# A change to a kernel

A Trainium2 kernel in raw Bass. Each change is traced through the code before it is run; then its result is given, and at the end why.

## The inputs

From the reference program:

~~~python
kernel_name = 'mk_adj_preln_d2_adj_64_eb52b3'
_drawn_inputs = setup_inputs
def setup_inputs(seed: int = 0):
    np.random.seed(seed)
    _w = jnp.asarray
    def _rec_inputs():
        import jax
        import jax.numpy as jnp
        _gk = jax.random.key(seed)
        x = -0.006082 + 1.001 * jax.random.normal(jax.random.fold_in(_gk, 1), (128, 128, 64), jnp.float32)
        _a = jax.random.bernoulli(jax.random.fold_in(_gk, 2), 0.0625, (128, 128, 128))
        _a = jnp.logical_or(_a, jnp.swapaxes(_a, -1, -2))
        _a = jnp.logical_or(_a, jnp.eye(128, dtype=bool))
        _af = _a.astype(jnp.float32)
        _af = _af * jax.random.uniform(jax.random.fold_in(_gk, 3), (128, 128, 128), jnp.float32, 0.05, 4.42607)
        adj = _af
        return x, adj
    x, adj = _rec_inputs()
    def _L0_gnn_setup():
        import jax, jax.numpy as jnp
        import numpy as np
        key = jax.random.key(seed)
        ks = jax.random.split(key, 6)
        B, N, F, H, O = (2, 512, 64, 192, 64)
        x = jax.random.normal(ks[0], (B, N, F), dtype=jnp.float32)
        adj = jax.random.normal(ks[1], (B, N, N), dtype=jnp.float32)
        W1 = jax.random.normal(ks[2], (2 * F, H), dtype=jnp.float32) * (1.0 / np.sqrt(2 * F))
        b1 = jax.random.normal(ks[3], (H,), dtype=jnp.float32) * 0.02
        W2 = jax.random.normal(ks[4], (H, O), dtype=jnp.float32) * (1.0 / np.sqrt(H))
        b2 = jax.random.normal(ks[5], (O,), dtype=jnp.float32) * 0.02
        return {'x': x, 'adj': adj, 'W1': W1, 'b1': b1, 'W2': W2, 'b2': b2}
    _L0_gnn_all = _L0_gnn_setup()
    _L0_gnn_in = {k: v for k, v in _L0_gnn_all.items() if k in ('W1', 'b1', 'W2', 'b2', )}
    del _L0_gnn_all
    def _L1_gnn_setup():
        import jax, jax.numpy as jnp
        import numpy as np
        B, N, F_IN, F_OUT = (32, 2048, 64, 64)
        key = jax.random.key(seed)
        k1, k2, k3 = jax.random.split(key, 3)
        vertices = jax.random.normal(k1, (B, N, F_IN), dtype=jnp.float32)
        g_mat = jax.random.uniform(k2, (B, N, N), dtype=jnp.float32)
        W = jax.random.normal(k3, (F_OUT, F_IN), dtype=jnp.float32) * (1.0 / np.sqrt(F_IN))
        return {'vertices': vertices, 'g_mat': g_mat, 'W': W}
    _L1_gnn_all = _L1_gnn_setup()
    _L1_gnn_in = {k: v for k, v in _L1_gnn_all.items() if k in ('W', )}
    del _L1_gnn_all
    return {
        "x": x,
        "adj": adj,
        "L0_gnn_W1": _L0_gnn_in["W1"],
        "L0_gnn_b1": _L0_gnn_in["b1"],
        "L0_gnn_W2": _L0_gnn_in["W2"],
        "L0_gnn_b2": _L0_gnn_in["b2"],
        "L1_gnn_W": _L1_gnn_in["W"],
    }
def setup_inputs(seed=0):
    import zlib
    import numpy as np
    out = dict(_drawn_inputs(seed))
    spreads = {}
    factors = {}
    for name, (base, spread) in spreads.items():
        noise = np.random.default_rng([zlib.crc32(name.encode()), seed]).standard_normal(out[name].shape)
        drawn = base * np.exp(spread * noise) if base else spread * noise
        out[name] = jnp.asarray(drawn.astype(out[name].dtype))
    for name, factor in factors.items():
        out[name] = (out[name] * factor).astype(out[name].dtype)
    return out
~~~

## The kernel

This version passes the check below. Parts that the changes do not touch are left out, as marked.

~~~python
from contextlib import ExitStack
import concourse.bass as bass
from concourse import mybir
F32 = mybir.dt.float32
F16 = mybir.dt.float16
I32 = mybir.dt.int32
ALU = mybir.AluOpType
ACT = mybir.ActivationFunctionType
AX_X = mybir.AxisListType.X
EPS = 1e-5
SLOTS = 4
BANKS = 2
PER_BANK = SLOTS // BANKS
ROW_SLOTS = 3
RING = 3
REGULAR = 4
CHUNKS = REGULAR + 1
COVERED = REGULAR * SLOTS
PARTS = 8
GROUP = 2
QUAD = 4
HOT_RING = 6
BODY = 12
STORE = 4
def gnn_kernel(nc, x, adjT, W1a, W1b, b1, W2, b2, W3T, CONSTS, out):
    N, B, F = x.shape
    H = W1a.shape[1]
    O = W2.shape[1]
    H2 = H - N
    ROW = PER_BANK * H
    PER_PART = B // PARTS
    QUADS = PER_PART // QUAD
    GROUPS = PARTS // GROUP
    LOOPED = (N - COVERED) // SLOTS
    RECIPROCAL = 4096 // (2 * ROW_SLOTS) + 1
    assert N == 128 and 2 * F == N and B == N and F == O and N < H <= 256 and ROW <= 512 and 2 * H + 2 * O <= 512 and 4 * N <= 512
    assert BODY % 2 == 0 and CHUNKS * BODY % RING == 0 and REGULAR * BODY // 2 % HOT_RING == 0 and HOT_RING == REGULAR + 2 and ROW_SLOTS <= SLOTS and PER_BANK * H <= 512 and QUADS + 2 <= RING * BANKS
    with ExitStack() as ctx:
        def sb(name, shape, dt=F32):
            return ctx.enter_context(nc.sbuf_tensor(name, shape, dt))
        def sem(name):
            return ctx.enter_context(nc.semaphore(name))
        x_all = sb("x_all", [N, B, F])
        adj_all = sb("adj_all", [N, B, N])
        mask_all = sb("mask_all", [N, B, N], F16)
        code_kj = mask_all
        code_jk = sb("code_jk", [N, B, N], F16)
        w_parts = sb("w_parts", [N, 2, 3 * H], F16)
        w2a = sb("w2a", [N, O])
        w2b = sb("w2b", [H2, O])
        w3t = sb("w3t", [F, O])
        b2_rows = sb("b2_rows", [N, O])
        consts = sb("consts", [N, 3, N])
        before, ident, count = consts[:, 0, :], consts[:, 1, :], consts[:, 2, :]
        loop_codes = sb("loop_codes", [N, SLOTS])
        to_scale = sb("to_scale", [N, 4])
        to_scale_i = to_scale[:, :].bitcast(I32)
        ones_row = sb("ones_row", [1, N])
        ident_h = sb("ident_h", [N, N], F16)
        count_h = sb("count_h", [N, N], F16)
        ones_h = sb("ones_h", [N, N], F16)
        count_off = sb("count_off", [1, N], F16)
        ones = sb("ones", [N, N])
        half_power = sb("half_power", [N, 1])
        rstd1 = sb("rstd1", [N, B])
        shift1 = sb("shift1", [N, B])
        deg = sb("deg", [N, B])
        all_fit = sb("all_fit", [1, 1])
        any_loops = sb("any_loops", [1, 1], I32)
        loops = sb("loops", [1, 2, B], I32)
        first_row = sb("first_row", [N, B])
        end_row = sb("end_row", [N, B])
        first_code = sb("first_code", [N, B], F16)
        spare = sb("spare", [N, B])
# ... lines 75 to 77 left out
        P = sb("P", [N, 2, H])
        PQ = sb("PQ", [N, 2, 2, 2 * H], F16)
# ... lines 80 to 88 left out
        owned = scratch[:, 15 * B:16 * B]
        upto = scratch[:, 16 * B:17 * B]
        w_pq = scratch[:, 6 * B:6 * B + 3 * H]
        w1b = scratch[:, 19 * B:19 * B + H]
        coder = scratch[:, 21 * B:22 * B].bitcast(F16)[:, 0:N]
        mom = sb("mom", [N, 4, B])
        onehot_row = sb("onehot_row", [N, SLOTS, N], F16)
        from_first = sb("from_first", [N, N], F16)
        owner = sb("owner", [N, 2, N], F16)
        ownerT = sb("ownerT", [N, 2, N])
        code_row = sb("code_row", [N, N], F16)
        start = sb("start", [N, PER_BANK, H])
        acc = sb("acc", [N, 2, BANKS, ROW])
        relu_row = sb("relu_row", [N, ROW_SLOTS, H])
        sums_T = sb("sums_T", [N, 3, N])
        hmT, aggT = sums_T[:, 0:2, :], sums_T[0:F, 2, :]
        bias = sb("bias", [N, F])
        stats2 = sb("stats2", [N, 6])
        mv = sb("mv", [N, 2, 2])
        ve2 = sb("ve2", [N, 1])
        neg2 = sb("neg2", [N, 2])
        rstd2 = sb("rstd2", [N, 2])
        shift2 = sb("shift2", [N, 2])
        h2 = sb("h2", [N, 2, F])
        ring = ctx.enter_context(nc.psum_tensor("ring", [N, RING, BANKS, 512], F32))
        prep = ctx.enter_context(nc.psum_tensor("prep", [N, 512], F32))
        post = ctx.enter_context(nc.psum_tensor("post", [N, 512], F32))
        slots = [ring[:, k, :, :].rearrange("p a (s w) -> p a s w", s=PER_BANK)[:, :, :, 0:H] for k in range(RING)]
# ... lines 117 to 119 left out
        pq_ps, out1_ps, out2_ps = prep[:, 0:2 * H], prep[:, 2 * H:2 * H + O], prep[:, 2 * H + O:2 * H + 2 * O]
        sums_T_ps = post[:, 0:3 * N].rearrange("p (k n) -> p k n", k=3)
        h1T_ps = post[:, 3 * N:4 * N]
        code_row_ps, ownerT_ps = post[:, 0:N], post[:, N:2 * N]
# ... lines 124 to 128 left out
        weights_ready = sem("weights_ready")
# ... lines 130 to 160 left out
        rows_summed = sem("rows_summed")
        rows_ready = sem("rows_ready")
        onehot_row_ready = sem("onehot_row_ready")
        seeded = sem("seeded")
        gathered = sem("gathered")
        summed = sem("summed")
        relu_row_ready = sem("relu_row_ready")
        onehot_loop_ready = sem("onehot_loop_ready")
        loop_codes_ready = sem("loop_codes_ready")
        loop_seeded = sem("loop_seeded")
        loop_gathered = sem("loop_gathered")
        loop_summed = sem("loop_summed")
        half_ready = sem("half_ready")
        hm_ready = sem("hm_ready")
        half_row_ready = sem("half_row_ready")
        hm_row_ready = sem("hm_row_ready")
        sums_T_ready = sem("sums_T_ready")
        bias_ready = sem("bias_ready")
        xb_ready = sem("xb_ready")
        x1_ready = sem("x1_ready")
        stats2_ready = sem("stats2_ready")
        mv_ready = sem("mv_ready")
        ve2_ready = sem("ve2_ready")
        rstd2_ready = sem("rstd2_ready")
        neg2_ready = sem("neg2_ready")
        norm2_ready = sem("norm2_ready")
# ... lines 187 to 189 left out
        HOT_AT = ((0, 1, 2, 4), (1, 2, 3, 4))
        HEAD, TAIL = 3, 4
        LATE = PARTS - 1
        def lead(step, lo=-HEAD, hi=0):
            for b in range(lo, hi):
                step(b, b % BODY)
        def load_any(eng):
            eng.wait_ge(any_loops_ready, 1)
            return eng.snap(eng.value_load(any_loops[0:1, 0:1], min_val=0, max_val=1))
# ... lines 199 to 213 left out
        def exists(b):
            return not isinstance(b, int) or 0 <= b < B
        def place(u, i):
            return (CHUNKS * u + i) % RING
        def hot_place(pair, i):
            return (REGULAR * pair + i) % HOT_RING
        def load(eng, which, b):
            return eng.value_load(loops[0:1, which, bass.ds(b, 1)], min_val=0,
                                  max_val=LOOPED * (1 if which else B))
# ... lines 223 to 225 left out
        def wait_apart(eng, semaphore, value):
            if not isinstance(value, int):
                eng.reg_mov(until[eng.engine], value)
                eng.wait_ge(weights_ready, 1)
                value = until[eng.engine]
            eng.wait_ge(semaphore, value)
        block = ctx.enter_context(nc.Block())
        @block.sync
        def _(sp):
            sp.dma_start(consts[:, :, :], CONSTS).then_inc(consts_in, 16)
            for g in range(PARTS):
                b = slice(g * PER_PART, (g + 1) * PER_PART)
                sp.dma_start(adj_all[:, b, :], adjT[:, b, :]).then_inc(adj_in[g], 16)
                sp.dma_start(x_all[:, b, :], x[:, b, :]).then_inc(x_in[g], 16)
            with sp.Fori(0, B // STORE) as t:
                sp.wait_ge(y_ready, t * STORE + STORE)
                b = bass.ds(t * STORE, STORE)
                sp.dma_start(out[:, b, :], x_all[:, b, :]).then_inc(stored, 16)
            sp.wait_ge(stored, 16 * B // STORE)
        @block.tensor
        def _(pe):
            def codes(g):
                pe.wait_ge(mask_ready, g + 1)
                for q in range(QUADS):
                    quad = g * QUADS + q
                    later = not isinstance(g, int) or g > 0
                    if later:
                        pe.wait_ge(code_kj_ready, quad - QUADS + 1)
                    nc.tensor.matmul(bank[q], coder, mask_all[:, bass.ds(QUAD * quad, QUAD), :], start=True, stop=True)
                    if q >= 2 or later:
                        if isinstance(g, int) and quad - 2 >= LATE * QUADS:
                            pe.wait_ge(late_codes_ready, quad - 2 - LATE * QUADS + 1)
                        else:
                            pe.wait_ge(code_jk_ready, quad - 2 + 1)
                    for i in range(QUAD):
                        mask = mask_all[:, QUAD * quad + i, :]
                        last = nc.tensor.matmul(bank[QUADS + q % 2][:, i * N:(i + 1) * N], mask, coder, start=True, stop=True)
                    last.then_inc(codes_summed, 1)
# ... lines 264 to 266 left out
            nc.tensor.matmul(post[0:1, 0:N], to_scale[:, 0:1], ident, start=True,
                             stop=True).then_inc(largest_seen, 1)
            pe.wait_ge(largest_ready, 2)
            nc.tensor.matmul(post[:, N:N + 1], ones_row[:, :], to_scale[0:1, 1:2], start=True, stop=True).then_inc(largest_seen, 1)
            with pe.Fori(2, LATE) as g:
                codes(g)
            pe.wait_ge(weights_ready, 2)
            def slot(to, s):
                return slots[to][:, s // PER_BANK, s % PER_BANK, :]
            def gather(dst, parts, hot):
                for s, to in enumerate(dst):
                    for part in range(2):
                        last = nc.tensor.matmul(to, hot(s), parts[:, part, H:2 * H], start=False, stop=(part == 1),
                                                skip_group_check=True)
                return last
            def step(b, u, looped=False):
                main = exists(b)
                parts = PQ[:, u % 2]
                for i in range(CHUNKS):
                    if main:
                        if i == 0:
                            pe.wait_ge(pq_ready, b + 1)
                        if i < REGULAR:
                            if u % 2 == 0:
                                pe.wait_ge(onehot_ready, b * (REGULAR // 2) + i + 1)
                            dst = [slot(place(u, i), s) for s in range(SLOTS)]
                            hot = lambda s: onehot[:, hot_place(u // 2, i), s, u % 2, :]
                            pe.wait_ge(seeded, b * REGULAR + i + 1)
                        else:
                            pe.wait_ge(p_part_ready, b + 1)
                            pe.wait_ge(summed, b * REGULAR + 2)
                            dst = [row_slots[place(u, i)][:, s, :] for s in range(ROW_SLOTS)]
                            for bank_ in range(BANKS):
# ... lines 300 to 304 left out
                            pe.wait_ge(onehot_row_ready, b + 1)
                            hot = lambda s: onehot_row[:, s, :]
                        gather(dst, parts, hot).then_inc(gathered, 1)
                    if i == 0 and main:
                        pe.wait_ge(owner_ready, b + 1)
                        if exists(b - 2):
                            pe.wait_ge(sums_T_ready, b - 1)
                        else:
                            pe.wait_ge(h1T_ready, b + 2)
                        own = owner[:, u % 2, :]
                        nc.tensor.matmul(code_row_ps, code_jk[:, b, :], own, start=True, stop=False)
                        nc.tensor.matmul(code_row_ps, first_code[:, bass.ds(b, 1)].broadcast_to([N, N]), own, start=False, stop=False)
                        nc.tensor.matmul(code_row_ps, ones_h[0:1, :], count_off[:, :], start=False, stop=True)
                        nc.tensor.matmul(ownerT_ps, own, ident_h[:, :], start=True, stop=True).then_inc(rows_summed, 1)
                    if i == 1:
                        if exists(b - 5):
                            pe.wait_ge(y_ready, b - 4)
                        elif exists(b - 3):
                            pe.wait_ge(x1_ready, b - 2)
                        elif exists(b):
                            pe.wait_ge(pq_ready, b + 1)
                        if exists(b + 1):
                            pe.wait_ge(h1T_ready, b + 2)
                            for part in range(2):
                                nc.tensor.matmul(pq_ps, h1T[:, :], w_parts[:, part, 0:2 * H], start=(part == 0), stop=False,
                                                 skip_group_check=True)
                            last = nc.tensor.matmul(pq_ps[:, 0:H], ones_h[:, :], w_parts[:, 0, 2 * H:3 * H], start=False, stop=True,
                                                    skip_group_check=True)
                        if exists(b - 2):
                            pe.wait_ge(sums_T_ready, b - 1)
                            nc.tensor.matmul(out1_ps, hmT[:, 0, :], w2a[:, :], start=True, stop=False)
                            last = nc.tensor.matmul(out1_ps, hmT[0:H2, 1, :], w2b[:, :], start=False, stop=True)
                        if exists(b - 4):
                            pe.wait_ge(sums_T_ready, b - 1)
                            last = nc.tensor.matmul(out2_ps, aggT[:, :], w3t[:, :], start=True, stop=True)
                        if exists(b + 1) or exists(b - 2) or exists(b - 4):
                            last.then_inc(mixed, 1)
                    if i == 3:
                        if main:
                            pe.wait_ge(rows_ready, b + 1)
                        if exists(b + 2):
                            pe.wait_ge(h1_split, b + 3)
                            last = nc.tensor.matmul(h1T_ps, h1_parts[:, u % 2, :, :], ident_h[:, :], start=True, stop=True)
                        if exists(b - 1):
                            pe.wait_ge(hm_ready, b)
                            pe.wait_ge(hm_row_ready, b)
                            hm, hm_row = acc[:, (u + 1) % 2, 0, :], relu_row[:, :, :].rearrange("p s h -> p (s h)")
                            for k, h in enumerate((slice(0, N), slice(N, 2 * N))):
                                nc.tensor.matmul(sums_T_ps[:, k, :], hm[:, h], ident, start=True, stop=False)
                                last = nc.tensor.matmul(sums_T_ps[:, k, :], hm_row[:, h], ownerT[:, (u + 1) % 2, :], start=False, stop=True)
                        if exists(b - 3):
                            pe.wait_ge(h2_ready, b - 2)
                            last = nc.tensor.matmul(sums_T_ps[:, 2, :], h2[:, :, :], adj_all[:, b - 3, :], start=True, stop=True)
                        if exists(b + 2) or exists(b - 1) or exists(b - 3):
                            last.then_inc(transposed, 1)
                if main and looped:
                    first, n = load(nc.tensor, 0, b), load(nc.tensor, 1, b)
                    with nc.tensor.If(n > 0):
                        with nc.tensor.Fori(0, n) as k:
                            pe.wait_ge(onehot_loop_ready, first + k + 1)
                            pe.wait_ge(loop_seeded, first + k + 1)
                            gather([slot(place(u, CHUNKS), s) for s in range(SLOTS)], parts, lambda s: onehot_row[:, s, :]).then_inc(loop_gathered, 1)
            lead(step, hi=-1)
            codes(LATE)
# ... lines 369 to 372 left out
            nc.tensor.matmul(tables[:, 0, :], ones[:, :], rows, start=True, stop=True)
            nc.tensor.matmul(tables[:, 1, :], rows, ones[:, :], start=True, stop=True).then_inc(rows_summed, 1)
            def write_ring(banks):
                for k in banks:
                    last = nc.tensor.matmul(bank[k], ident_h[:, :], code_jk[:, 0:QUAD, :], start=True, stop=True)
                return last
# ... lines 379 to 382 left out
            nc.tensor.matmul(tables[:, 2, :], upto, owned, start=True, stop=True)
            nc.tensor.matmul(tables[:, 3, :], too_many, before, start=True, stop=True).then_inc(owned_sums, 1)
            write_ring(range(QUADS, RING * BANKS - 1))
            some = load_any(nc.tensor)
            pe.wait_ge(tables_ready, 1)
            write_ring([RING * BANKS - 1]).then_inc(ring_ready, 1)
            graphs(nc.tensor, step, some)
        @block.scalar
        def _(act):
            with nc.allow_non_contiguous_dma("small weights"):
                for dst, src in ((w_pq[0:F, 0:H], W1a), (w_pq[F:2 * F, 0:H], W1a), (w1b[0:F], W1b), (w1b[F:2 * F], W1b),
                                 (w_pq[:, 2 * H:3 * H], b1.partition_broadcast(N))):
                    act.dma_start(dst, src).then_inc(first_weights_in, 16)
                for dst, src in ((w2a[:, :], W2[0:N, :]), (w2b[:, :], W2[N:H, :]), (w3t[:, :], W3T),
                                 (b2_rows[:, :], b2.partition_broadcast(N))):
                    act.dma_start(dst, src).then_inc(weights_in, 16)
            def codes(g):
                for q in range(QUADS):
                    quad = g * QUADS + q
                    b = bass.ds(QUAD * quad, QUAD)
                    wait_apart(act, codes_summed, quad + 1)
                    nc.scalar.copy(code_kj[:, b, :], bank[q].rearrange("p (b j) -> p b j", b=QUAD)).then_inc(code_kj_ready, 1)
                    if not isinstance(g, int) or g < LATE:
                        nc.scalar.copy(code_jk[:, b, :], bank[QUADS + q % 2].rearrange("p (b k) -> p b k", b=QUAD)).then_inc(code_jk_ready, 1)
            def seed(to, src):
                return nc.scalar.copy(slots[to], src.unsqueeze(1).unsqueeze(1).broadcast_to([N, BANKS, PER_BANK, H]))
            def start_sums(b):
                nc.scalar.activation(start[:, 0, :], pq_ps[:, 0:H], ACT.Relu, scale=spare[:, bass.ds(b, 1)]).then_inc(start_ready, 1)
            def step(b, u, looped=False):
                main = exists(b)
                for i in range(CHUNKS):
                    if main and i < REGULAR:
                        if i == 0:
                            act.wait_ge(p_ready, b + 1)
                        if i in (0, 1) and exists(b - 1):
                            act.wait_ge(summed, b * REGULAR - 1 + i)
                        if i == 2 and exists(b - 1):
                            act.wait_ge(relu_row_ready, b)
                        if i == 3:
                            act.wait_ge(summed, b * REGULAR + 1)
                        seed(place(u, i), P[:, u % 2, :]).then_inc(seeded, 1)
                    if i == 0 and exists(b + 1):
# ... lines 425 to 428 left out
                    if i == 0 and (exists(b - 2) or exists(b - 4)):
# ... lines 430 to 432 left out
                        parts = slice(0 if exists(b - 2) else 2, 3 if exists(b - 4) else 2)
                        nc.scalar.copy(sums_T[:, parts, :], sums_T_ps[:, parts, :]).then_inc(sums_T_ready, 1)
                    if i == 1 and exists(b - 1):
                        act.wait_ge(gathered, b * CHUNKS)
                        if exists(b - 2):
                            act.wait_ge(transposed, b + 2)
                        nc.scalar.activation(relu_row[:, :, :], row_slots[place(u, -1)], ACT.Relu).then_inc(relu_row_ready, 1)
                    if i == 1 and main:
                        act.wait_ge(rows_summed, b + 2)
# ... lines 442 to 444 left out
                        if exists(b - 2):
                            act.wait_ge(transposed, b + 2)
                        nc.scalar.copy(ownerT[:, u % 2, :], ownerT_ps).then_inc(rows_ready, 1)
                    if i == 3 and exists(b + 1):
                        act.wait_ge(mixed, b + 2)
# ... lines 450 to 469 left out
                if main and looped:
                    first, n = load(nc.scalar, 0, b), load(nc.scalar, 1, b)
                    with nc.scalar.If(n > 0):
                        act.wait_ge(summed, b * REGULAR + 3)
                        with nc.scalar.Fori(0, n) as k:
                            wait_apart(act, loop_summed, first + k + 1)
                            seed(place(u, CHUNKS), P[:, u % 2, :]).then_inc(loop_seeded, 1)
                        wait_apart(act, loop_summed, first + n + 1)
                        act.reg_mov(until[act.engine], first + n)
            codes(0)
# ... lines 480 to 496 left out
        @block.vector
        def _(dve):
            done = [0]
            def chain(ins):
                done[0] += 1
                ins.then_inc(dve_step, 1)
                dve.wait_ge(dve_step, done[0])
            nc.vector.memset(ones[:, :], 1.0)
            nc.vector.memset(ones_row[:, :], 1.0)
            nc.vector.memset(half_power[:, :], -0.5)
            nc.vector.memset(ones_h[:, :], 1.0)
            nc.vector.memset(h2[:, 1, :], 0.0)
            nc.vector.memset(start[:, :, :], 0.0).then_inc(loop_summed, 1)
            dve.wait_ge(consts_in, 16)
            nc.vector.tensor_tensor(upto, before, ident, ALU.add)
            nc.vector.scalar_tensor_tensor(coder, before, 2.0, ident, ALU.mult, ALU.add)
            nc.vector.tensor_scalar(count_h[:, :], count, 1.0, None, ALU.mult)
            nc.vector.tensor_scalar(count_off[:, :], count[0:1, :], -2.0 * ROW_SLOTS, None, ALU.mult)
            nc.vector.tensor_scalar(ident_h[:, :], ident, 1.0, None, ALU.mult).then_inc(weights_ready, 1)
            def mask(g):
                b = slice(g * PER_PART, (g + 1) * PER_PART)
                dve.wait_ge(adj_in[g], 16)
                nc.vector.tensor_scalar(mask_all[:, b, :], adj_all[:, b, :], 0.0, None, ALU.is_gt).then_inc(mask_ready, 1)
            def scale():
                dve.wait_ge(first_weights_in, 16 * 5)
                nc.vector.tensor_scalar(w_pq[:, H:2 * H], w1b, -1.0, None, ALU.mult)
                chain(nc.vector.tensor_tensor(w_pq[:, 0:H], w_pq[:, 0:H], w1b, ALU.add))
                nc.vector.tensor_reduce(to_scale[:, 0:1], w_pq[:, :], AX_X, ALU.max, apply_absolute_value=True).then_inc(largest_ready, 1)
                dve.wait_ge(largest_seen, 1)
                nc.vector.tensor_reduce(to_scale[0:1, 1:2], post[0:1, 0:N], AX_X, ALU.max).then_inc(largest_ready, 1)
                dve.wait_ge(largest_seen, 2)
                chain(nc.vector.tensor_copy(to_scale[:, 2:3], post[:, N:N + 1]))
# ... lines 529 to 534 left out
                chain(nc.vector.scalar_tensor_tensor(w_parts[:, 1, :], w_pq[:, :], to_scale[:, 2:3], w_parts[:, 0, :], ALU.mult,
                                                     ALU.subtract))
                nc.vector.tensor_copy(w_parts[F:2 * F, 0, 2 * H:3 * H], w_parts[F:2 * F, 1, 2 * H:3 * H]).then_inc(weights_ready, 1)
            def late_codes(g):
                for q in range(QUADS):
                    b = slice((g * QUADS + q) * QUAD, (g * QUADS + q + 1) * QUAD)
                    dve.wait_ge(codes_summed, g * QUADS + q + 1)
                    nc.vector.tensor_copy(code_jk[:, b, :], bank[QUADS + q % 2].rearrange("p (b k) -> p b k", b=QUAD)).then_inc(late_codes_ready, 1)
            def second_part(b, u):
                nc.vector.tensor_tensor(PQ[:, u % 2, 1, H:2 * H], pq_ps[:, H:2 * H], PQ[:, u % 2, 0, H:2 * H],
                                        ALU.subtract).then_inc(pq_ready, 1)
            m_even, m_odd, s_even, s_odd = (stats1[:, :, k] for k in (1, 4, 2, 5))
            for g in range(PARTS):
# ... lines 548 to 557 left out
                    scale()
                dve.wait_ge(stats1_ready, g // GROUP + 1)
                b = slice((g - GROUP + 1) * PER_PART, (g + 1) * PER_PART)
                nc.vector.tensor_tensor(mom[:, 0, b], m_even[:, b], m_odd[:, b], ALU.add)
                nc.vector.tensor_tensor(mom[:, 1, b], m_even[:, b], m_odd[:, b], ALU.subtract)
                chain(nc.vector.tensor_tensor(mom[:, 2, b], s_even[:, b], s_odd[:, b], ALU.add))
                nc.vector.tensor_scalar(mom[:, 0, b], mom[:, 0, b], -0.5, None, ALU.mult)
                nc.vector.tensor_scalar(mom[:, 2, b], mom[:, 2, b], 1.0 / F**3, EPS / F**2, ALU.mult, ALU.add)
                chain(nc.vector.scalar_tensor_tensor(mom[:, 3, b], mom[:, 1, b], 0.25 / F**2, mom[:, 1, b], ALU.mult, ALU.mult))
                nc.vector.tensor_tensor(mom[:, 3, b], mom[:, 3, b], mom[:, 2, b], ALU.add).then_inc(moments_ready, 1)
            dve.wait_ge(weights_in, 16 * 4)
            nc.vector.tensor_scalar(w2a[:, :], w2a[:, :], to_scale[:, 3:4], None, ALU.mult)
            nc.vector.tensor_scalar(w2b[:, :], w2b[:, :], to_scale[0:H2, 3:4], None, ALU.mult).then_inc(weights_ready, 1)
            late_codes(PARTS - 1)
            dve.wait_ge(code_jk_ready, LATE * QUADS)
            dve.wait_ge(late_codes_ready, (PARTS - LATE) * QUADS)
            chain(nc.vector.tensor_scalar(rows_i, code_jk[:, :, N - 1], float(1 + 2 * (ROW_SLOTS - 1 - COVERED)), float(RECIPROCAL),
                                          ALU.add, ALU.mult))
            chain(nc.vector.tensor_scalar(rows_i, rows_i, 12, None, ALU.arith_shift_right))
            nc.vector.tensor_scalar(rows, rows_i, 0.0, None, ALU.max).then_inc(rows_counted, 1)
            chain(nc.vector.tensor_scalar(edges_i, code_jk[:, :, N - 1], 1.0, None, ALU.add))
            chain(nc.vector.tensor_scalar(edges_i, edges_i, 1, None, ALU.arith_shift_right))
            chain(nc.vector.tensor_copy(deg[:, :], edges_i))
            dve.wait_ge(p_ready, 1)
            second_part(0, 0)
# ... lines 583 to 585 left out
            nc.vector.tensor_scalar(too_many, tables[:, 1, :], float(N), None, ALU.is_gt)
            nc.vector.tensor_tensor(owned, rows, fits, ALU.mult).then_inc(owned_ready, 1)
            dve.wait_ge(owned_ready, 1)
            chain(nc.vector.tensor_reduce(all_fit[:, :], fits[0:1, :], AX_X, ALU.min))
            nc.vector.tensor_scalar(any_loops[:, :], all_fit[:, :], -1.0, 1.0, ALU.mult, ALU.add).then_inc(any_loops_ready, 1)
            chain(nc.vector.scalar_tensor_tensor(spare[:, :], owned, -float(ROW_SLOTS), deg[:, :], ALU.mult, ALU.add))
            chain(nc.vector.scalar_tensor_tensor(spare[:, :], fits, float(SLOTS * LOOPED), spare[:, :], ALU.mult, ALU.add))
# ... lines 593 to 597 left out
            chain(nc.vector.tensor_tensor(first_row[:, :], tables[:, 2, :], owned, ALU.subtract))
            nc.vector.tensor_scalar(first_code[:, :], first_row[:, :], 2.0 * ROW_SLOTS, None, ALU.mult).then_inc(tables_ready, 1)
            dve.wait_ge(tables_ready, 1)
            def hot(b, u, i, s):
                return nc.vector.tensor_scalar(onehot[:, hot_place(u // 2, i), s, :, :], code_kj[:, bass.ds(b, 2), :],
                                               2.0 * (SLOTS * i + s) + 1.0, None, ALU.is_equal)
            def prepare(b, u, i):
                if i in HOT_AT[u % 2] and exists(b - u % 2 + 2):
                    k = u % 2 * REGULAR + HOT_AT[u % 2].index(i)
                    for s in range(2):
                        last = hot(b - u % 2 + 2, u - u % 2 + 2, k // 2, k % 2 * 2 + s)
                        if k % 2 * 2 + s == SLOTS - 1:
                            last.then_inc(onehot_ready, 1)
            def consume(u, to, first):
                sums = acc[:, u % 2].rearrange("p a (s h) -> p a s h", h=H)
                so_far = start[:, :, :].unsqueeze(1).broadcast_to([N, BANKS, PER_BANK, H]) if first else sums
                return nc.vector.scalar_tensor_tensor(sums, slots[to], 0.0, so_far, ALU.max, ALU.subtract if first else ALU.add)
            def step(b, u, looped=False):
                main = exists(b)
                at = bass.ds(b + 1, 1)
                for i in range(CHUNKS):
# ... lines 619 to 635 left out
                    if i == 0 and exists(b + 1):
                        if main:
                            dve.wait_ge(owner_ready, b + 1)
                        nc.vector.tensor_scalar(from_first[:, :], count_h[:, :], first_row[:, at], None, ALU.is_ge).then_inc(from_ready, 1)
                    if i == 1 and exists(b + 1):
                        dve.wait_ge(from_ready, b + 2)
                        nc.vector.scalar_tensor_tensor(owner[:, (u + 1) % 2, :], count_h[:, :], end_row[:, at], from_first[:, :], ALU.is_lt,
                                                       ALU.mult).then_inc(owner_ready, 1)
                    if i == 2 and main:
                        dve.wait_ge(rows_ready, b + 1)
                        for s in range(ROW_SLOTS):
                            last = nc.vector.tensor_scalar(onehot_row[:, s, :], code_row[:, :], 2.0 * (COVERED + s) + 1.0, None,
                                                           ALU.is_equal)
                        last.then_inc(onehot_row_ready, 1)
                    if i == 3 and exists(b - 2):
                        dve.wait_ge(xb_ready, b - 1)
                        dve.wait_ge(mixed, b + 2)
                        if exists(b + 1):
                            dve.wait_ge(start_ready, b + 2)
                        nc.vector.tensor_tensor(x_all[:, b - 2, :], x_all[:, b - 2, :], out1_ps, ALU.add).then_inc(x1_ready, 1)
                    if i == 4 and exists(b - 4):
                        dve.wait_ge(mixed, b + 2)
                        nc.vector.tensor_tensor(x_all[:, b - 4, :], x_all[:, b - 4, :], out2_ps, ALU.add).then_inc(y_ready, 1)
                    if i == REGULAR:
                        prepare(b, u, i)
# ... lines 661 to 663 left out
                if main and looped:
                    first, n = load(nc.vector, 0, b), load(nc.vector, 1, b)
                    with nc.vector.If(n > 0):
                        with nc.vector.Fori(0, n) as k:
                            edges = bass.ds(k * SLOTS + COVERED, SLOTS)
                            wait_apart(dve, summed, b * REGULAR + REGULAR)
                            dve.wait_ge(gathered, b * CHUNKS + CHUNKS)
                            nc.vector.tensor_scalar(loop_codes[:, :], count_h[:, edges], 2.0, 1.0, ALU.mult,
                                                    ALU.add).then_inc(loop_codes_ready, 1)
                            wait_apart(dve, loop_codes_ready, first + k + 1)
                            for s in range(SLOTS):
                                last = nc.vector.tensor_scalar(onehot_row[:, s, :], code_kj[:, b, :],
                                                               loop_codes[:, s:s + 1], None, ALU.is_equal)
                            last.then_inc(onehot_loop_ready, 1)
                            dve.wait_ge(loop_summed, first + k + 1)
                            dve.wait_ge(loop_gathered, first + k + 1)
                            consume(u, place(u, CHUNKS), False).then_inc(loop_summed, 1)
            lead(step)
            graphs(nc.vector, step, load_any(nc.vector))
        @block.gpsimd
        def _(pool):
            def step(b, u, looped=False):
                if exists(b - 1):
                    if looped:
                        pool.wait_ge(loop_summed, load(nc.gpsimd, 0, b - 1) + load(nc.gpsimd, 1, b - 1) + 1)
                    pool.wait_ge(summed, b * REGULAR)
                    half = acc[:, (u + 1) % 2, 0, :]
                    nc.gpsimd.tensor_tensor(half, half, acc[:, (u + 1) % 2, 1, :], ALU.add).then_inc(half_ready, 1)
                    pool.wait_ge(half_ready, b)
                    nc.gpsimd.tensor_tensor(half[:, 0:H], half[:, 0:H], half[:, H:2 * H], ALU.add).then_inc(hm_ready, 1)
                if exists(b - 1):
                    pool.wait_ge(relu_row_ready, b)
                    sums = relu_row[:, 0, :]
                    for s in range(1, ROW_SLOTS):
                        last = nc.gpsimd.tensor_tensor(sums, sums, relu_row[:, s, :], ALU.add)
                        if s < ROW_SLOTS - 1:
                            last.then_inc(half_row_ready, 1)
                            pool.wait_ge(half_row_ready, (b - 1) * (ROW_SLOTS - 2) + s)
                    last.then_inc(hm_row_ready, 1)
                if exists(b - 3):
                    k = (u + 1) % 2
                    wait_apart(pool, mv_ready, b - 2)
                    nc.gpsimd.tensor_scalar(ve2[:, :], mv[:, k, 1:2], EPS, None, ALU.add).then_inc(ve2_ready, 1)
                    nc.gpsimd.tensor_scalar(neg2[:, k:k + 1], mv[:, k, 0:1], -1.0, None, ALU.mult).then_inc(neg2_ready, 1)
                    pool.wait_ge(ve2_ready, b - 2)
                    if exists(b - 4):
                        pool.wait_ge(norm2_ready, b - 3)
                    if exists(b - 5):
                        pool.wait_ge(h2_ready, b - 4)
                    nc.gpsimd.tensor_tensor(rstd2[:, k:k + 1], ve2[:, :], half_power[:, :], ALU.pow).then_inc(rstd2_ready, 1)
                    pool.wait_ge(neg2_ready, b - 2)
                    pool.wait_ge(rstd2_ready, b - 2)
                    nc.gpsimd.tensor_tensor(shift2[:, k:k + 1], neg2[:, k:k + 1], rstd2[:, k:k + 1], ALU.mult).then_inc(norm2_ready, 1)
                if exists(b + 1):
                    pool.wait_ge(p_ready, b + 2)
                    nc.gpsimd.tensor_tensor(PQ[:, (u + 1) % 2, 1, 0:H], P[:, (u + 1) % 2, :], PQ[:, (u + 1) % 2, 0, 0:H],
                                            ALU.subtract).then_inc(p_part_ready, 1)
                if exists(b - 1):
                    wait_apart(pool, h1_ready, b)
                    if exists(b - 2):
                        pool.wait_ge(xb_ready, b - 1)
                    nc.gpsimd.tensor_tensor(bias[:, :], b2_rows[:, :], deg[:, bass.ds(b - 1, 1)].broadcast_to([N, F]),
                                            ALU.mult).then_inc(bias_ready, 1)
                    wait_apart(pool, bias_ready, b)
                    nc.gpsimd.tensor_tensor(x_all[:, b - 1, :], x_all[:, b - 1, :], bias[:, :], ALU.add).then_inc(xb_ready, 1)
                if exists(b + 3):
                    if exists(b + 1):
                        pool.wait_ge(transposed, b + 2)
                    wait_apart(pool, h1_ready, b + 4)
                    nc.gpsimd.tensor_scalar(h1_parts[:, (u + 1) % 2, 0, :], h1[:, (u + 1) % 2, :], 1.0, None, ALU.mult).then_inc(h1_part_ready, 1)
                    pool.wait_ge(h1_part_ready, b + 4)
                    nc.gpsimd.tensor_tensor(h1_parts[:, (u + 1) % 2, 1, :], h1[:, (u + 1) % 2, :], h1_parts[:, (u + 1) % 2, 0, :],
                                            ALU.subtract).then_inc(h1_split, 1)
            for g in range(GROUPS):
                b = slice(g * GROUP * PER_PART, (g + 1) * GROUP * PER_PART)
                pool.wait_ge(moments_ready, g + 1)
                nc.gpsimd.tensor_tensor(rstd1[:, b], mom[:, 3, b], half_power[:, :].broadcast_to([N, GROUP * PER_PART]),
                                        ALU.pow).then_inc(pool_step, 1)
                pool.wait_ge(pool_step, g + 1)
                nc.gpsimd.tensor_tensor(shift1[:, b], mom[:, 0, b], rstd1[:, b], ALU.mult).then_inc(norm1_ready, 1)
                if g > 0 and g < GROUPS - 1:
                    lead(step, lo=g - 1 - HEAD, hi=g - HEAD)
# ... lines 746 to 750 left out
def kernel(x, adj, L0_gnn_W1, L0_gnn_b1, L0_gnn_W2, L0_gnn_b2, L1_gnn_W):
# ... lines 752 to 754 left out
    F = x.shape[2]
    N = x.shape[1]
# ... lines 757 to 769 left out
    args = [nc.dram_tensor(n + "_dram", a.shape, mybir.dt.from_np(a.dtype), kind="ExternalInput").ap()
            for n, a in arrays.items()]
    out = nc.dram_tensor("out_dram", arrays["x_nbf"].shape, F32, kind="ExternalOutput").ap()
# ... lines 773 to 776 left out
~~~

## The check

Each version is built for the chip and then run in the instruction-level simulator with its race detector on. The run must end, and the outputs must be finite and agree with the reference within bounds. A version can fail by a data race, a semaphore race, a deadlock, NaN or inf, wrong values, a read of memory that it has not written, or a refusal by the build. The simulator fills memory that was never written with NaN and refuses most reads of bytes that still belong to an earlier tile.

## Change 1, to the kernel above

~~~diff
--- before.py
+++ after.py
@@ -47,8 +47,8 @@
         code_jk = sb("code_jk", [N, B, N], F16)
         w_parts = sb("w_parts", [N, 2, 3 * H], F16)
         w2a = sb("w2a", [N, O])
-        w2b = sb("w2b", [H2, O])
-        w3t = sb("w3t", [F, O])
+        w2b = sb("w2b", [N, O])
+        w3t = sb("w3t", [N, O])
         b2_rows = sb("b2_rows", [N, O])
         consts = sb("consts", [N, 3, N])
         before, ident, count = consts[:, 0, :], consts[:, 1, :], consts[:, 2, :]
@@ -59,7 +59,7 @@
         ident_h = sb("ident_h", [N, N], F16)
         count_h = sb("count_h", [N, N], F16)
         ones_h = sb("ones_h", [N, N], F16)
-        count_off = sb("count_off", [1, N], F16)
+        count_off = sb("count_off", [N, N], F16)
         ones = sb("ones", [N, N])
         half_power = sb("half_power", [N, 1])
         rstd1 = sb("rstd1", [N, B])
@@ -98,10 +98,11 @@
         ownerT = sb("ownerT", [N, 2, N])
         code_row = sb("code_row", [N, N], F16)
         start = sb("start", [N, PER_BANK, H])
-        acc = sb("acc", [N, 2, BANKS, ROW])
+        acc_space = sb("acc", [N, 2, BANKS * ROW + N - H2])
+        acc = acc_space[:, :, 0:BANKS * ROW].rearrange("p g (a w) -> p g a w", a=BANKS)
         relu_row = sb("relu_row", [N, ROW_SLOTS, H])
         sums_T = sb("sums_T", [N, 3, N])
-        hmT, aggT = sums_T[:, 0:2, :], sums_T[0:F, 2, :]
+        hmT, aggT = sums_T[:, 0:2, :], sums_T[:, 2, :]
         bias = sb("bias", [N, F])
         stats2 = sb("stats2", [N, 6])
         mv = sb("mv", [N, 2, 2])
@@ -170,8 +171,6 @@
         loop_seeded = sem("loop_seeded")
         loop_gathered = sem("loop_gathered")
         loop_summed = sem("loop_summed")
-        half_ready = sem("half_ready")
-        hm_ready = sem("hm_ready")
         half_row_ready = sem("half_row_ready")
         hm_row_ready = sem("hm_row_ready")
         sums_T_ready = sem("sums_T_ready")
@@ -314,7 +313,7 @@
                         own = owner[:, u % 2, :]
                         nc.tensor.matmul(code_row_ps, code_jk[:, b, :], own, start=True, stop=False)
                         nc.tensor.matmul(code_row_ps, first_code[:, bass.ds(b, 1)].broadcast_to([N, N]), own, start=False, stop=False)
-                        nc.tensor.matmul(code_row_ps, ones_h[0:1, :], count_off[:, :], start=False, stop=True)
+                        nc.tensor.matmul(code_row_ps, ones_h[:, :], count_off[:, :], start=False, stop=True)
                         nc.tensor.matmul(ownerT_ps, own, ident_h[:, :], start=True, stop=True).then_inc(rows_summed, 1)
                     if i == 1:
                         if exists(b - 5):
@@ -333,7 +332,7 @@
                         if exists(b - 2):
                             pe.wait_ge(sums_T_ready, b - 1)
                             nc.tensor.matmul(out1_ps, hmT[:, 0, :], w2a[:, :], start=True, stop=False)
-                            last = nc.tensor.matmul(out1_ps, hmT[0:H2, 1, :], w2b[:, :], start=False, stop=True)
+                            last = nc.tensor.matmul(out1_ps, hmT[:, 1, :], w2b[:, :], start=False, stop=True)
                         if exists(b - 4):
                             pe.wait_ge(sums_T_ready, b - 1)
                             last = nc.tensor.matmul(out2_ps, aggT[:, :], w3t[:, :], start=True, stop=True)
@@ -346,12 +345,16 @@
                             pe.wait_ge(h1_split, b + 3)
                             last = nc.tensor.matmul(h1T_ps, h1_parts[:, u % 2, :, :], ident_h[:, :], start=True, stop=True)
                         if exists(b - 1):
-                            pe.wait_ge(hm_ready, b)
+                            if looped:
+                                pe.wait_ge(loop_summed, load(nc.tensor, 0, b - 1) + load(nc.tensor, 1, b - 1) + 1)
+                            pe.wait_ge(summed, b * REGULAR)
                             pe.wait_ge(hm_row_ready, b)
-                            hm, hm_row = acc[:, (u + 1) % 2, 0, :], relu_row[:, :, :].rearrange("p s h -> p (s h)")
-                            for k, h in enumerate((slice(0, N), slice(N, 2 * N))):
-                                nc.tensor.matmul(sums_T_ps[:, k, :], hm[:, h], ident, start=True, stop=False)
-                                last = nc.tensor.matmul(sums_T_ps[:, k, :], hm_row[:, h], ownerT[:, (u + 1) % 2, :], start=False, stop=True)
+                            hm_row = relu_row[:, :, :].rearrange("p s h -> p (s h)")
+                            for k in range(2):
+                                for s in range(SLOTS):
+                                    hm = acc_space[:, (u + 1) % 2, s * H + k * N:s * H + (k + 1) * N]
+                                    nc.tensor.matmul(sums_T_ps[:, k, :], hm, ident, start=(s == 0), stop=False, is_transpose=True)
+                                last = nc.tensor.matmul(sums_T_ps[:, k, :], hm_row[:, k * N:(k + 1) * N], ownerT[:, (u + 1) % 2, :], start=False, stop=True)
                         if exists(b - 3):
                             pe.wait_ge(h2_ready, b - 2)
                             last = nc.tensor.matmul(sums_T_ps[:, 2, :], h2[:, :, :], adj_all[:, b - 3, :], start=True, stop=True)
@@ -393,7 +396,7 @@
                 for dst, src in ((w_pq[0:F, 0:H], W1a), (w_pq[F:2 * F, 0:H], W1a), (w1b[0:F], W1b), (w1b[F:2 * F], W1b),
                                  (w_pq[:, 2 * H:3 * H], b1.partition_broadcast(N))):
                     act.dma_start(dst, src).then_inc(first_weights_in, 16)
-                for dst, src in ((w2a[:, :], W2[0:N, :]), (w2b[:, :], W2[N:H, :]), (w3t[:, :], W3T),
+                for dst, src in ((w2a[:, :], W2[0:N, :]), (w2b[0:H2, :], W2[N:H, :]), (w3t[0:F, :], W3T),
                                  (b2_rows[:, :], b2.partition_broadcast(N))):
                     act.dma_start(dst, src).then_inc(weights_in, 16)
             def codes(g):
@@ -506,12 +509,15 @@
             nc.vector.memset(half_power[:, :], -0.5)
             nc.vector.memset(ones_h[:, :], 1.0)
             nc.vector.memset(h2[:, 1, :], 0.0)
+            nc.vector.memset(w2b[H2:N, :], 0.0)
+            nc.vector.memset(w3t[F:N, :], 0.0)
+            nc.vector.memset(acc_space[:, :, BANKS * ROW:], 0.0)
             nc.vector.memset(start[:, :, :], 0.0).then_inc(loop_summed, 1)
             dve.wait_ge(consts_in, 16)
             nc.vector.tensor_tensor(upto, before, ident, ALU.add)
             nc.vector.scalar_tensor_tensor(coder, before, 2.0, ident, ALU.mult, ALU.add)
             nc.vector.tensor_scalar(count_h[:, :], count, 1.0, None, ALU.mult)
-            nc.vector.tensor_scalar(count_off[:, :], count[0:1, :], -2.0 * ROW_SLOTS, None, ALU.mult)
+            nc.vector.tensor_scalar(count_off[:, :], count, ident[:, 0:1], -2.0 * ROW_SLOTS, ALU.mult, ALU.mult)
             nc.vector.tensor_scalar(ident_h[:, :], ident, 1.0, None, ALU.mult).then_inc(weights_ready, 1)
             def mask(g):
                 b = slice(g * PER_PART, (g + 1) * PER_PART)
@@ -567,7 +573,7 @@
                 nc.vector.tensor_tensor(mom[:, 3, b], mom[:, 3, b], mom[:, 2, b], ALU.add).then_inc(moments_ready, 1)
             dve.wait_ge(weights_in, 16 * 4)
             nc.vector.tensor_scalar(w2a[:, :], w2a[:, :], to_scale[:, 3:4], None, ALU.mult)
-            nc.vector.tensor_scalar(w2b[:, :], w2b[:, :], to_scale[0:H2, 3:4], None, ALU.mult).then_inc(weights_ready, 1)
+            nc.vector.tensor_scalar(w2b[0:H2, :], w2b[0:H2, :], to_scale[0:H2, 3:4], None, ALU.mult).then_inc(weights_ready, 1)
             late_codes(PARTS - 1)
             dve.wait_ge(code_jk_ready, LATE * QUADS)
             dve.wait_ge(late_codes_ready, (PARTS - LATE) * QUADS)
@@ -684,14 +690,6 @@
         def _(pool):
             def step(b, u, looped=False):
                 if exists(b - 1):
-                    if looped:
-                        pool.wait_ge(loop_summed, load(nc.gpsimd, 0, b - 1) + load(nc.gpsimd, 1, b - 1) + 1)
-                    pool.wait_ge(summed, b * REGULAR)
-                    half = acc[:, (u + 1) % 2, 0, :]
-                    nc.gpsimd.tensor_tensor(half, half, acc[:, (u + 1) % 2, 1, :], ALU.add).then_inc(half_ready, 1)
-                    pool.wait_ge(half_ready, b)
-                    nc.gpsimd.tensor_tensor(half[:, 0:H], half[:, 0:H], half[:, H:2 * H], ALU.add).then_inc(hm_ready, 1)
-                if exists(b - 1):
                     pool.wait_ge(relu_row_ready, b)
                     sums = relu_row[:, 0, :]
                     for s in range(1, ROW_SLOTS):
~~~

### Trace

1. The diff in order. With N=128, F=64, H=192: H2=64, ROW=384, BANKS*ROW=768.
 - `w2b`, `w3t` grow to 128 partitions, and `count_off` from [1,N] to [N,N].
 - `acc_space` is [128, 2, 832]; `acc` is a [128,2,2,384] view of its first 768 columns.
 - `aggT` takes all partitions of `sums_T`.
 - Semaphores `half_ready` and `hm_ready` go.
 - Three matmuls now contract over 128 rows: the `count_off` one, the `w2b` one and the `w3t` one.
 - PE step i==3 waits on `loop_summed` (looped) and `summed` in place of `hm_ready`, then does four `is_transpose` matmuls per k and the row matmul.
 - The weight DMAs target `w2b[0:H2]` and `w3t[0:F]`.
 - Three DVE memsets are added, `count_off` gets a new formula, and the `w2b` scaling is sliced.
 - The Pool block that halved `acc` is removed.

2. Who writes the new bytes? `w2b[64:128]` and `w3t[64:128]` come from memsets starting at partition 64; the DMAs fill partitions 0..63, so the two writers are disjoint. `acc_space[:, :, BANKS * ROW:]` covers columns 768..831 of both halves. All three memsets precede `ident_h ... .then_inc(weights_ready, 1)` on DVE, a strict FIFO engine, and PE passes `pe.wait_ge(weights_ready, 2)` before the main steps. The w2b scaling touches partitions 0..63 only, with a matching `to_scale[0:H2, 3:4]`. Writers are present and ordered.

3. Is `count_off` the same quantity? Row p is `count[p] * ident[p,0] * -6`. Row 0 gives -6*count; the other rows give a signed zero. Magnitudes are at most a few hundred and even, so fp16 holds them exactly. With `ones_h[:, :]` as the stationary operand the 128-row sum equals the old single-row product. The inputs follow `dve.wait_ge(consts_in, 16)`. One pointer scalar plus an immediate is a legal tensor_scalar.

4. Do the slices stay in bounds? `s * H + k * N`: s=0,k=0 is 0..127; s=0,k=1 is 128..255; s=3,k=0 is 576..703; s=3,k=1 is 704..831, exactly the width. Slot s of `acc` starts at 192*s, because two banks of two slots are contiguous (0, 192, 384, 576). For k=1 the last 64 columns are the next slot's values or the zeroed pad. These land on partitions 64..127 of `sums_T[:,1,:]` and meet `w2b` rows 64..127, which are zero. `hm_row[:, 128:256]` stays inside 576 and was already read that way. Everything is finite, so 0 times it adds nothing.

5. `aggT`, partitions 64..127: `sums_T_ps[:, 2, :]` is the product with `h2[:, :, :]`, 128 columns, of which `h2[:, 1, :]` is memset to 0. Those rows are written as zeros and copied by ACT over all partitions. `w3t` is zero there too. No NaN path.

6. Does the transpose group accumulate? For each k the flags are start at s=0, then False for s=1..3, then the row matmul with stop. The Trainium skill's PSUM page says that a transpose of 1- or 2-byte elements never accumulates. These operands, `acc_space` and `ident`, are F32 and so is the output. The same page says that an fp32 transpose sets the written bits, and names only the narrow ones as never adding. The first transpose clears bits and overwrites; the next three and the matmul add. The sum is the four slots' transpose, equal to the old two-level Pool addition up to rounding order. How the builder treats `is_transpose` with start=False is not printed; this is the remaining doubt.

7. Other groups in bank `post`: the start on k=1 clears bits for the whole bank, but k=0 is finished by then, and k=2 follows as one start/stop matmul. `h1T_ps` is complete before k=0. No group is open when another starts.

8. Bank conflict with ACT on `post`: on main steps `pe.wait_ge(rows_ready, b + 1)` follows ACT's copy of `ownerT_ps`, its last read there. At b=128, not main, PE has already waited `sums_T_ready` 127 at i==1, and step 128's copy is increment 127. So dropping the `hm_ready` wait exposes nothing.

9. Does PE read complete sums? Four consumes per graph give `summed` >= 4b after graph b-1: b=1 waits 4, b=64 waits 256, b=128 waits 512. Looped, `loop_summed` starts at 1, so first+n+1 means that all loops of b-1 have landed. Both semaphores have DVE as their only incrementer, and only grow.

10. Could these waits lock? At i==3 on a main step PE already needs `seeded` 4b+4, behind which ACT waited `summed` 4b+1, beyond 4b. The loops of b-1 need `loop_gathered` from the end of PE step b-1, earlier on the same queue. No cycle. `load(nc.tensor, 0, b - 1)` uses the form PE uses for b; b-1=127 is the largest index.

11. Overwriting `acc`: graph b+1's first consume writes the half that PE reads at step b. DVE's wait is left out. The old code had PE read columns 0..255 of that half ahead of the same `transposed` increment, and one consume instruction writes the whole half, so the ordering already required covers columns 256..831. The pad is never rewritten.

12. What else did Pool's removed waits guard? Pool writes `PQ[...,1,0:H]` for b+1 into the buffer of graph b-1. It still waits `relu_row_ready` b, behind which ACT waited `gathered` 5b, so the regular and row reads of b-1 are over. The printed loop gathers read only columns H:2H. `h1_parts` keeps `transposed` b+2; `x_all` and `bias` keep their own waits. No printed line still uses the removed semaphores.

13. View and space: `acc[:, u % 2].rearrange("p a (s h) -> ...")` still sees 384 contiguous columns. Growth is 2*64*4 = 512 bytes per partition; `w2b`, `w3t` and `count_off` already reserved their bytes on all partitions. The total cannot be formed, because allocations are left out, and the growth is small.

14. Weighing: no certain fault appears. The riskiest new access is PE's direct read of all four slots of `acc_space`, closed by `pe.wait_ge(summed, b * REGULAR)` with the looped `loop_summed` wait. The residual risk is accumulation of fp32 transposes, supported by step 6. The forecast is that the version passes.

Verdict before the run: it passes the check (chance of passing: 82 in 100).

### Result

The version passed the check. It also gave the right result on a Trainium2 chip.

## Why change 1 passed

A near version failed with a data race:

~~~text
RaceCondition: Single-core race (core 0)
WRITE(count_off) without proper synchronization with prior op WRITE(count_off) which is DVE instruction #8, but this WRITE is only synchronized with DVE instructions through #0.
Prior Instruction I-24014 : DVE Memset out=[dt.uint32@count_off_set:[[64, 128], [1, 64]]] mode=Const constant=0 
Current Instruction I-24021 : DVE TensorScalarPtr out=[dt.float16@count_off_set:[[128, 1], [1, 128]]] in=[dt.float32@consts_set+256:[[384, 1], [1, 128]], -6] op0=AluOpType.mult reverse0=False op1=AluOpType.bypass reverse1=False apply_transpose=False is_tensor_scalar_addr=False is_scalar_tensor_tensor=False is_tensor_tensor_scan=False negate_second_output=False 
~~~

From that version to this one:

~~~diff
--- before.py
+++ after.py
@@ -512,5 +512,4 @@
             nc.vector.memset(w2b[H2:N, :], 0.0)
             nc.vector.memset(w3t[F:N, :], 0.0)
-            nc.vector.memset(count_off[:, :], 0.0)
             nc.vector.memset(acc_space[:, :, BANKS * ROW:], 0.0)
             nc.vector.memset(start[:, :, :], 0.0).then_inc(loop_summed, 1)
@@ -519,5 +518,5 @@
             nc.vector.scalar_tensor_tensor(coder, before, 2.0, ident, ALU.mult, ALU.add)
             nc.vector.tensor_scalar(count_h[:, :], count, 1.0, None, ALU.mult)
-            nc.vector.tensor_scalar(count_off[0:1, :], count[0:1, :], -2.0 * ROW_SLOTS, None, ALU.mult)
+            nc.vector.tensor_scalar(count_off[:, :], count, ident[:, 0:1], -2.0 * ROW_SLOTS, ALU.mult, ALU.mult)
             nc.vector.tensor_scalar(ident_h[:, :], ident, 1.0, None, ALU.mult).then_inc(weights_ready, 1)
             def mask(g):
~~~

The rule comes from the message: a write over bytes that an earlier DVE instruction wrote must be synchronised with it, even on the same queue. Widening the contraction to 128 rows means that `count_off`, `w2b` and `w3t` need filling below their data, `count_off` and `w2b` with zeros, and this filling is where the change could most easily break.

The near version cleared all of `count_off` with `nc.vector.memset(count_off[:, :], 0.0)`, the eighth DVE instruction, then wrote row 0 with a tensor_scalar. The only wait between them is `dve.wait_ge(consts_in, 16)`, which orders a DMA. The checker named I-24014 and I-24021 and said that the second was synchronised with DVE only "through #0".

This version drops the memset and forms the whole tensor in one instruction, `nc.vector.tensor_scalar(count_off[:, :], count, ident[:, 0:1], -2.0 * ROW_SLOTS, ALU.mult, ALU.mult)`. Column 0 of the identity keeps row 0 and zeroes the rest, so no second write exists.

The other fills avoid the overlap by partitions: `w2b[H2:N, :]` and `w3t[F:N, :]` are cleared, while the DMAs and the scaling touch `w2b[0:H2, :]` and `w3t[0:F, :]`. The pad of `acc_space` is written only once in the printed lines. PE reads the slots after `pe.wait_ge(summed, b * REGULAR)`, with the `loop_summed` wait in the looped case.

The trace in hindsight. The forecast was right. Steps 2, 4 and 9 decided it: disjoint fills, slices that end at column 832, and waits that cover all four slots. Step 3 proved the values of `count_off` but never noted that a single write replaces a clear plus a row write, which is the point the near run tests. The result settles the doubt in step 6: fp32 transposes with `start=False` built and added correctly, in the simulator and on the chip. Step 11 rested on a left-out DVE wait, step 9's four consumes on left-out lines, step 8's last read partly on left-out ACT lines, and step 3 on the left-out contents of `CONSTS`.

To carry over. When an operand is widened with zero padding, check that a zero fill and a data write that are both on the Vector queue touch disjoint bytes, are one instruction, or have between them an explicit drain or a wait that covers the first.
